# A change to a kernel

A Trainium2 kernel in raw Bass. Each change is traced through the code before it is run; then its result is given, and at the end why.

## The inputs

From the reference program:

~~~python
kernel_name = 'mk_conv_preact_d4_conv_nchw64_r2_cbf0e9'
~~~

The reference program's inputs, by name, type and shape:

~~~text
x: float32 [16, 32, 64, 64]
L0_conv_weight: float32 [32, 32, 6, 6]
L0_conv_bias: float32 [32]
L1_conv_offset_w: float32 [18, 32, 3, 3]
L1_conv_offset_b: float32 [18]
L1_conv_prelu_a: float32 [1]
L1_conv_dconv_w: float32 [32, 4, 3, 3]
L1_conv_dconv_b: float32 [32]
L2_conv_conv_w: float32 [4, 32, 32, 3, 3]
L2_conv_ds_w: float32 [32, 32, 1, 1]
L2_conv_bn_gamma: float32 [5, 32]
L2_conv_bn_beta: float32 [5, 32]
L2_conv_bn_mean: float32 [5, 32]
L2_conv_bn_var: float32 [5, 32]
L3_conv_W_conv: float32 [32, 32, 3, 3]
L3_conv_b_conv: float32 [32]
L3_conv_W_edge: float32 [32, 32]
L3_conv_W_att1: float32 [4, 32]
L3_conv_b_att1: float32 [4]
L3_conv_W_att2: float32 [32, 4]
L3_conv_b_att2: float32 [32]
~~~

## The kernel

This version passes the check below. Parts that the changes do not touch are left out, as marked.

~~~python
from contextlib import ExitStack
import concourse.bass as bass
from concourse import mybir
F32 = mybir.dt.float32
BF16 = mybir.dt.bfloat16
I32 = mybir.dt.int32
ALU = mybir.AluOpType
ACT = mybir.ActivationFunctionType
AX = mybir.AxisListType
N, C, H, W = 16, 32, 64, 64
STRIPS = 4
P = STRIPS * C
RS = H // STRIPS
PIX = RS * W
HALF = PIX // 2
PR, PW = RS + 2, W + 2
TAPS = 9
CORNERS = 4
FREQ = 6
TR, TC = RS // 4, W // 4
NT = TR * TC
SUB = PIX // 128
Q = STRIPS * SUB
OFFC = 2 * TAPS
PARTS = 8
JB = Q // PARTS
IDX = 4
# ... lines 28 to 38 stand in the diff
WQ = 4
WT = WIN // WQ
ROWS = 2 * PAIRS + WIN
# ... lines 42 to 48 left out
A_DVE = ["moments0", "spread0", "norm0", "freqs", "inverse", "x1", "moments1", "spread1", "norm1", "offsets_read",
         "index", "selectors", "weights", "hats"]
A_PE = (["mean0", "var0"] + [f"freq{a}" for a in range(FREQ)] + ["mean1", "var1", "offconva"]
        + [f"patch{j}" for j in PATCH_ORDER[0]] + ["offconvb"] + [f"patch{j}" for j in PATCH_ORDER[1]]
        + ["offsets", "coords"])
A_ACT = (["std0"] + [f"freq{a}" for a in range(FREQ)] + ["conv", "std1", "windows", "offconva"]
# ... lines 55 to 60 left out
         "std3", "edgea", "edgeb", "squeeze", "excite"]
V_BIAS0, V_BIASD, V_GAMMA, V_BETA, V_MEAN, V_VAR, V_BIAS3, V_ATT2 = 0, 1, 2, 7, 12, 17, 22, 23
NVEC = 24
# ... lines 64 to 72 stand in the diff
    return isinstance(n, int) and n == 0
class Events:
    def __init__(self, sem, names):
        self.sem, self.names = sem, names
    def at(self, n, name):
        return n * len(self.names) + self.names.index(name) + 1
class Chain:
    def __init__(self, eng, sem):
        self.eng, self.sem, self.n = eng, sem, 0
    def add(self, ins):
        self.n += 1
        ins.then_inc(self.sem, 1)
        return self.n
    def upto(self, n):
        self.eng.wait_ge(self.sem, n)
    def join(self):
        self.eng.wait_ge(self.sem, self.n)
    def step(self, ins):
        self.add(ins)
        self.join()
# ... lines 93 to 97 left out
def schedule(eng, chain, slot, prepare=None):
# ... lines 99 to 113 left out
def build(nc, x, w0, w1off, w1d, w2t, w2n, wds, w3t, w3e, watt1, watt2, vecs, off_bias, prelu_a, batt1, out):
    with ExitStack() as ctx:
        def sb(name, shape, dt=F32):
            return ctx.enter_context(nc.sbuf_tensor(name, shape, dt))
        def psum(name, shape):
            return ctx.enter_context(nc.psum_tensor(name, shape, F32))
# ... lines 120 to 129 stand in the diff
        one_col = sb("one_col", [P, 1])
        minus_row = sb("minus_row", [P, 1])
        group_mask = sb("group_mask", [P, 8])
        vec = sb("vec", [P, NVEC])
# ... lines 134 to 136 left out
        w_freq = sb("w_freq", [P, FREQ * FREQ, STRIPS, C])
        w_off = sb("w_off", [P, TAPS, STRIPS, OFFC])
        w_dconv = sb("w_dconv", [P, CHUNKS, 8, 4])
        w_dense = sb("w_dense", [P, DT, 8, 4])
# ... lines 141 to 151 left out
        x1_next = sb("x1_next", [P, PIX])
# ... lines 153 to 157 left out
        w_next = sb("w_next", [P, Q, GTAPS, CORNERS])
        idx_next = sb("idx_next", [P, Q * GTAPS], I32)
        bn_a = sb("bn_a", [P, 2, 6])
        mv_a = sb("mv_a", [P, 8])
        ring = [sb(f"ring{j}", [P, 2, gathers(j), PATCH]) for j in range(JB)]
        idx_part = sb("idx_part", [P, IDX, JB * GTAPS], I32)
        w_cur = sb("w_cur", [P, Q, GTAPS, CORNERS])
        row_in = [sb(f"row_in{b}", [P, PAIRS, HALF]) for b in range(2)]
        select = [sb(f"select{b}", [P, PAIRS, HALF]) for b in range(2)]
        col_hat = [sb(f"col_hat{b}", [P, WT, HALF]) for b in range(2)]
# ... lines 168 to 174 stand in the diff
        xn_c = sb("xn_c", [P, PR, PW])
        act_c = sb("act_c", [P, PR, PW], BF16)
# ... lines 177 to 181 left out
        pool_c = sb("pool_c", [P, 4])
        hidden = sb("hidden", [4, 1])
# ... lines 184 to 190 stand in the diff
        off_in = sem("off_in")
        vec_in = sem("vec_in")
# ... lines 193 to 202 left out
        a_dve, a_pe, a_act = Events(sem("a_dve"), A_DVE), Events(sem("a_pe"), A_PE), Events(sem("a_act"), A_ACT)
# ... lines 204 to 221 left out
        tile_weighed = sem("tile_weighed")
        dense_folded = sem("dense_folded")
# ... lines 224 to 231 stand in the diff
        c_flat = wino_c[:].rearrange("p r b c -> p (r b c)")
        t_flat = wino_t[:].rearrange("p a b -> p (a b)")
        v_flat = wino_v[:].rearrange("p a r b c -> p (a r b c)")
        wino_y = c_flat[:, 0:16 * NT].rearrange("p (w r t) -> p w r t", w=4, r=4)
        off_rows = c_flat[0:STRIPS * OFFC, 0:PIX]
        windows = v_flat[:, 0:2 * (PIX + W)].rearrange("p (d x) -> p d x", d=2)
        assert 8 * Q * TAPS == FREQ * FREQ * NT
        off_t, cell = (t_flat[:, i * 2 * Q * TAPS:(i + 1) * 2 * Q * TAPS].rearrange("p (d q k) -> p d q k", d=2, k=TAPS)
                       for i in range(2))
# ... lines 241 to 248 stand in the diff
        zeros = values[:, 0, 0, 0:4].rearrange("p k c -> p (k c)")
        inner_a = xn_a[:, 1:RS + 1, 1:W + 1]
        inner_c = xn_c[:, 1:RS + 1, 1:W + 1]
        inner_act = act_c[:, 1:RS + 1, 1:W + 1]
        def rows(t):
            return t.rearrange("p (r w) -> p r w", w=W)
        raw = work_c[:].rearrange("p s f -> p (s f)")
        raw0 = stage[:].rearrange("p q k c -> p (q k c)")[:, 0:FREQ * FREQ * C]
# ... lines 257 to 274 left out
        def _(sp):
# ... lines 276 to 285 left out
            def halo(t, done):
                sp.dma_start(t[C:P, 0, 1:W + 1], t[0:P - C, RS, 1:W + 1]).then_inc(done, 16)
                sp.dma_start(t[0:P - C, RS + 1, 1:W + 1], t[C:P, 1, 1:W + 1]).then_inc(done, 16)
# ... lines 289 to 306 left out
            def load_rows(n, s):
                g, e = divmod(s, DT)
                lo, cols = dense_tap(e) * (H * W) + g * HALF, dense_cols(e)
                part = coord_table[bass.ds((n % 2) * ROWS, ROWS), lo:lo + cols]
# ... lines 311 to 318 left out
            def load_cols(n, s):
                g, e = divmod(s, DT)
                lo, cols = dense_tap(e) * (H * W) + g * HALF, dense_cols(e)
                part = coord_table[bass.ds((n % 2) * ROWS, ROWS), lo:lo + cols]
# ... lines 323 to 339 left out
            def a(n, s):
                if s == 0 and not known_zero(n):
                    sp.wait_ge(a_dve.sem, a_dve.at(n - 1, "x1"))
                    load_x(n)
                if s == 3:
                    sp.wait_ge(a_dve.sem, a_dve.at(n, "norm0"))
                    halo(xn_a, halo_a)
                    if known_zero(n):
                        load_later()
                if s == 18:
                    sp.wait_ge(a_dve.sem, a_dve.at(n, "norm1"))
                    halo(xn_a, halo_a)
                if s in (20, 22):
                    r = (s - 20) // 2
                    sp.wait_ge(a_act.sem, a_act.at(n, f"patch{PATCH_ORDER[r][-1]}"))
                    sp.dma_start(table[bass.ds((n % 2) * (H * W), H * W), :].rearrange("(q r p) f -> r p q f", r=2, p=P)[r],
                                 stage[:].rearrange("p q k c -> p q (k c)")).then_inc(table_out, 16)
                if s == 28:
                    sp.wait_ge(a_dve.sem, a_dve.at(n, "hats"))
                    sp.dma_start(coord_table[bass.ds((n % 2) * ROWS, ROWS), :].rearrange("r (a p) -> a r p", p=P),
                                 coords_t).then_inc(coords_out, 16)
                    load_image(n)
            def c(n, s):
                if s == 4:
                    sp.wait_ge(c_dve.sem, c_dve.at(n, "norm2"))
                    halo(xn_c, halo_c)
                if s in (8, 11, 14):
                    sp.wait_ge(c_dve.sem, c_dve.at(n, f"relu{(s - 8) // 3}"))
                    halo(act_c, halo_c)
                if s == 21:
                    sp.wait_ge(c_dve.sem, c_dve.at(n, "norm3"))
                    halo(xn_c, halo_c)
                if s == 26:
                    sp.wait_ge(c_dve.sem, c_dve.at(n, "out"))
                    for k in range(STRIPS):
                        sp.dma_start(out[bass.ds(n, 1), :, k * RS:(k + 1) * RS, :].rearrange("n c r w -> (n c) (r w)"),
                                     y_out[k * C:(k + 1) * C, :]).then_inc(out_stored, 16)
            def slot(n, s):
                if live(n + (s + 1) // SLOTS):
# ... lines 379 to 388 stand in the diff
        @block.gpsimd
        def _(pool):
# ... lines 391 to 394 left out
            chain.step(nc.gpsimd.memset(same_channel[:], 0.0))
            nc.gpsimd.affine_select(out=ident[:], in_=zeros, compare_op=ALU.not_equal, fill=1.0, base=0,
                                    pattern=[[-1, P]], channel_multiplier=1).then_inc(idents_ready, 1)
            sc = same_channel[:].rearrange("p (s c) -> p s c", c=C)
            for s in range(STRIPS):
                chain.step(nc.gpsimd.affine_select(out=sc, in_=sc, compare_op=ALU.not_equal, fill=1.0 / STRIPS,
                                                   base=-s * C, pattern=[[0, STRIPS], [-1, C]], channel_multiplier=1))
            nc.gpsimd.memset(eps_col[:], EPS).then_inc(idents_ready, 1)
# ... lines 403 to 409 stand in the diff
                chain.step(nc.gpsimd.iota(minus_row[ps], pattern=[[0, 1]], base=0, channel_multiplier=-1,
                                          allow_small_or_imprecise_dtypes=True))
# ... lines 412 to 418 left out
            with pool.Fori(0, N) as n:
                with pool.Fori(0, PARTS // IDX) as quad:
                    pool.wait_ge(table_out, n * 32 + 32)
                    for h in range(IDX):
                        pool.wait_ge(idx_placed, n * PARTS + quad * IDX + (h + 1))
                        for j in range(JB):
                            pool.wait_ge(weighted, freed)
                            pool.reg_add(freed, freed, 1)
                            for k in range(gathers(j)):
# ... lines 428 to 431 left out
                                ).then_inc(gathered[(h % 2) * JB + j], 16)
        @block.scalar
        def _(act):
# ... lines 435 to 437 left out
            for s in range(STRIPS):
                ps = slice(s * C, (s + 1) * C)
                nc.scalar.copy(w_freq[ps, :, s, :], raw0[ps, :].rearrange("p (f o) -> p f o", o=C)).then_inc(prep_act, 1)
            act.wait_ge(idents_ready, 2)
            act.wait_ge(vec_in, 16 * (2 * STRIPS + 1))
            nc.scalar.activation(prep_small[:, 0:5], vec[:, V_VAR:V_VAR + 5], ACT.Sqrt, bias=eps_col[:]
                                 ).then_inc(prep_act, 1)
            def prepare_rest():
                act.wait_ge(prep_pe, 1)
                nc.scalar.copy(w_down[:], ps_c[:, 0, 0:P]).then_inc(prep_act, 1)
# ... lines 448 to 454 stand in the diff
                act.wait_ge(row_in_in[s % 2], (n * (SLOTS // 2) + s // 2 + 1) * 32)
                if not known_zero(n) or s >= 2:
                    act.wait_ge(rows_made, (u - 1) * WT)
                sel = select[s % 2][:, :, 0:cols]
                nc.scalar.activation(sel, row_in[s % 2][:, :, 0:cols], ACT.Abs, bias=minus_row[:]).then_inc(row_in_read, 1)
                act.wait_ge(row_in_read, u + 1)
                nc.scalar.activation(sel, sel, ACT.Relu, bias=one_col[:], scale=-1.0).then_inc(select_made, 1)
            def place_image(n):
                act.wait_ge(image_in, (n + 1) * (16 * 2 * PAIRS))
                if not known_zero(n):
                    act.wait_ge(rows_made, n * (SLOTS * WT))
                last = PAIRS * WIN * C - 2 * C
                nc.scalar.copy(image_flat[:, 0:last], image_next[:, 0:last]).then_inc(image_ready, 1)
                nc.scalar.copy(image_flat[0:H, last:], image_next[0:H, last:]).then_inc(image_ready, 1)
            def turn(n, g, k):
                part = n * PARTS + g
                act.wait_ge(turned, part * CHUNKS + (k + 1))
# ... lines 472 to 492 stand in the diff
                    nc.scalar.activation(mv_a[:, 4:5], ps_a[:, 0, 1:2], ACT.Sqrt, bias=eps_col[:]).then_inc(a_act.sem, 1)
                if s in (10, 11):
                    for f in range(3 * (s - 10), 3 * (s - 9)):
                        act.wait_ge(a_pe.sem, a_pe.at(n, f"freq{f}"))
                        nc.scalar.copy(wino_m[:, f, :], ps_a[:, f % 2, 0:FREQ * NT]).then_inc(a_act.sem, 1)
                if s == 16:
                    act.wait_ge(a_dve.sem, a_dve.at(n, "inverse"))
                    dst = x1_next[:].rearrange("p (t r c w) -> p w r t c", t=TR, r=4, c=TC, w=4)
                    src = wino_y.rearrange("p w r (t c) -> p w r t c", c=TC)
                    for y in range(4):
                        if y == 3:
                            chain.join()
                        ins = nc.scalar.activation(dst[:, y], src[:, y], ACT.Identity, bias=vec[:, V_BIAS0:V_BIAS0 + 1])
                        if y < 3:
                            chain.add(ins)
                    ins.then_inc(a_act.sem, 1)
                if s == 18:
                    act.wait_ge(a_pe.sem, a_pe.at(n, "var1"))
                    nc.scalar.activation(mv_a[:, 4:5], ps_a[:, 0, 1:2], ACT.Sqrt, bias=eps_col[:]).then_inc(a_act.sem, 1)
                if s == 19:
                    act.wait_ge(halo_a, n * 64 + 64)
                    act.wait_ge(a_dve.sem, a_dve.at(n, "norm1"))
# ... lines 515 to 524 left out
                if s == 25:
                    act.wait_ge(a_dve.sem, a_dve.at(n, "index"))
                    place(n, 0)
                    place(n, 1)
                if s == 26:
                    act.wait_ge(a_pe.sem, a_pe.at(n, "coords"))
                    nc.scalar.copy(turned_in.rearrange("p d s -> p (d s)"), ps_a[:, 0, 0:3 * P]).then_inc(a_act.sem, 1)
            def off_rows_of(n, h):
                act.wait_ge(a_pe.sem, a_pe.at(n, "offconv" + "ab"[h]))
                nc.scalar.activation(off_rows[:, h * HALF:(h + 1) * HALF], ps_a[0:STRIPS * OFFC, 0], ACT.Identity,
                                     bias=offb[:]).then_inc(a_act.sem, 1)
# ... lines 536 to 546 left out
            def affine_half(n, name, i, h):
                act.wait_ge(c_pe.sem, c_pe.at(n, name + "ab"[h]))
                nc.scalar.activation(t_c[:, h * HALF:(h + 1) * HALF] if i < 4 else t_d[:, h * HALF:(h + 1) * HALF],
                                     ps_c[:, h], ACT.Identity, bias=bn_bias[:, i:i + 1],
                                     scale=bn_scale[:, i:i + 1]).then_inc(c_act.sem, 1)
            def c(n, s):
                if s == 4:
                    act.wait_ge(c_pe.sem, c_pe.at(n, "var2"))
                    nc.scalar.activation(mv_c[:, 4:5], ps_c[:, 0, 1:2], ACT.Sqrt, bias=eps_col[:]).then_inc(c_act.sem, 1)
                if s in (5, 6):
                    if s == 5:
                        act.wait_ge(out_stored, (n + 1) * (16 * STRIPS))
                    affine_half(n, "conv0", 0, s - 5)
                if s == 7:
                    affine(n, "down", 4)
                if s in (9, 12, 15):
                    affine(n, f"conv{s // 3 - 2}", s // 3 - 2)
                if s == 21:
                    act.wait_ge(c_pe.sem, c_pe.at(n, "var3"))
                    nc.scalar.activation(mv_c[:, 4:5], ps_c[:, 0, 1:2], ACT.Sqrt, bias=eps_col[:]).then_inc(c_act.sem, 1)
                if s in (23, 24):
                    h = s - 23
                    act.wait_ge(c_pe.sem, c_pe.at(n, "edge" + "ab"[h]))
                    nc.scalar.activation(t_c[:, h * HALF:(h + 1) * HALF], ps_c[:, h], ACT.Identity, bias=bias3[:],
                                         accum_out=pool_c[:, h:h + 1]).then_inc(c_act.sem, 1)
                if s == 25:
                    act.wait_ge(c_pe.sem, c_pe.at(n, "squeeze"))
                    nc.scalar.activation(hidden[:], ps_c[0:4, 0, 0:1], ACT.Relu, bias=b_att1[:],
                                         scale=1.0 / (H * W)).then_inc(c_act.sem, 1)
                    act.wait_ge(c_pe.sem, c_pe.at(n, "excite"))
                    nc.scalar.activation(attn[:], ps_c[:, 1, 0:1], ACT.Sigmoid, bias=vec[:, V_ATT2:V_ATT2 + 1]
                                         ).then_inc(c_act.sem, 1)
            def slot(n, s):
                g, e = divmod(s, DT)
                before = (n, g - 1) if g > 0 else (n - 1, PARTS - 1)
                if s == 0 and live(n):
                    place_image(n)
                if live(n + (s + 1) // SLOTS):
                    make_select(n + (s + 1) // SLOTS, (s + 1) % SLOTS)
                if e == 0:
# ... lines 587 to 602 stand in the diff
            v = nc.vector
            chain = Chain(dve, dve_chain)
# ... lines 605 to 608 left out
            chain.join()
# ... lines 610 to 612 left out
            def prepare_rest():
# ... lines 614 to 643 left out
                for s in range(STRIPS):
                    ps = slice(s * C, (s + 1) * C)
# ... lines 646 to 656 left out
                for s in range(STRIPS):
                    ps = slice(s * C, (s + 1) * C)
# ... lines 659 to 687 left out
            stt = v.scalar_tensor_tensor
# ... lines 689 to 721 left out
            def a(n, s):
                cols = [xn_a[:, :, j:j + 4 * TC - 3:4] for j in range(FREQ)]
# ... lines 724 to 754 left out
                if s == 9:
                    chain.join()
                    sums(rws, temps(TR * FREQ * TC, FREQ * TC),
                               [wino_v[:, a_].rearrange("p r b c -> p r (b c)") for a_ in range(FREQ)]).then_inc(a_dve.sem, 1)
                if s == 12:
                    dve.wait_ge(a_act.sem, a_act.at(n, f"freq{FREQ - 1}"))
# ... lines 761 to 767 left out
                if s == 15:
                    chain.join()
                    inverse_tail(my, temps(4 * NT, NT), y).then_inc(a_dve.sem, 1)
                if s == 16:
                    dve.wait_ge(a_act.sem, a_act.at(n, "conv"))
                    v.tensor_tensor(x1_next[:], x1_next[:], x0[:], ALU.add).then_inc(a_dve.sem, 1)
                    dve.wait_ge(a_dve.sem, a_dve.at(n, "x1"))
                    moments(x1_next, bn_a, mv_a, a_dve.sem)
# ... lines 776 to 781 left out
                if s == 23:
                    dve.wait_ge(a_pe.sem, a_pe.at(n, "offsets"))
                    for h in range(2):
                        for d in range(2):
                            if h * 2 + d == 3:
                                chain.join()
                            src = ps_a[:, h, 0:4 * STRIPS * OFFC].rearrange("p (j s d k) -> p j s d k", j=4, s=STRIPS, d=2)
                            dst = off[:, d].rearrange("p (s j) k -> p j s k", j=SUB)[:, 4 * h:4 * h + 4]
                            ins = v.tensor_copy(dst, src[:, :, :, d, :])
                            if h * 2 + d < 3:
                                chain.add(ins)
                    ins.then_inc(a_dve.sem, 1)
                    dve.wait_ge(vec_in, 16 * (2 * STRIPS + 1))
                    dve.wait_ge(a_dve.sem, a_dve.at(n, "offsets_read"))
# ... lines 796 to 802 stand in the diff
                    chain.step(v.tensor_scalar(t_, o_, ROUND, ROUND, ALU.add, ALU.subtract))
                    chain.step(v.tensor_tensor(c_, t_, o_, ALU.is_gt))
                    chain.step(v.tensor_tensor(c_, t_, c_, ALU.subtract))
                    chain.step(v.tensor_scalar(c_, c_, 0.0, float(H - 1), ALU.max, ALU.min))
                    chain.step(stt(hat[:, 0, 0], cell[:, 0], float(W), cell[:, 1], ALU.mult, ALU.add))
                    if not known_zero(n):
                        dve.wait_ge(idx_placed, n * PARTS)
                    chain.step(v.tensor_scalar(idx_next[:].rearrange("p (q k) -> p q k", k=GTAPS),
                                               hat[:, 0, 0, :, 0:GTAPS], base_row[:], None, ALU.add))
# ... lines 812 to 824 stand in the diff
                    lo = hat[:, 0].rearrange("p d q k -> p (d q k)")
                    hi = hat[:, 1].rearrange("p d q k -> p (d q k)")
                    chain.add(v.tensor_scalar(hi, t_, 0.0, None, ALU.max))
                    chain.step(v.tensor_scalar(lo, t_, -1.0, 1.0, ALU.mult, ALU.add))
                    chain.step(stt(lo, t_, 1.0, lo, ALU.add, ALU.min))
                    for i in range(CORNERS):
                        if i == CORNERS - 1:
                            chain.join()
                        ins = v.tensor_tensor(w_next[:, :, :, i], hat[:, i // 2, 0, :, 0:GTAPS],
# ... lines 834 to 836 left out
                    ins.then_inc(a_dve.sem, 1)
# ... lines 838 to 846 left out
                if s == 28:
# ... lines 848 to 853 left out
                    v.tensor_scalar(coords_t[:, 2 * PAIRS:], coords_t[:, 2 * PAIRS:], 1.0, 1.0, ALU.min, ALU.subtract
                                    ).then_inc(a_dve.sem, 1)
            def add_conv(n):
                dve.wait_ge(conv_saved, (n + 1) * PARTS)
                v.tensor_tensor(x2[:], conv_out[:], x1_cur[:], ALU.add).then_inc(x2_ready, 1)
            def weigh_tile(n, s, t):
                tile, cols = (n * SLOTS + s) * WT + t, dense_cols(s % DT)
                if t == 0:
                    dve.wait_ge(col_hat_in[s % 2], (n * (SLOTS // 2) + s // 2 + 1) * (16 * WQ))
                dve.wait_ge(rows_made, tile + 1)
                hat_t = col_hat[s % 2][:, t, 0:cols]
                v.tensor_tensor(hat_t, ps_r[:, (s + t) % 2, 0:cols], hat_t, ALU.mult).then_inc(tile_weighed, 1)
            def gathered_tile(g, j):
                return ring[j][:, g % 2]
            def weigh_corners(n, g, j):
# ... lines 869 to 875 stand in the diff
                tile = gathered_tile(g, j)
                return chain.add(v.tensor_tensor(tile[:, :, 0:2 * C], tile[:, :, 0:2 * C], tile[:, :, 2 * C:], ALU.add))
            def add_columns(n, g, j):
                part, tile = n * PARTS + g, gathered_tile(g, j)
                if not known_zero(n) or g >= 2:
                    dve.wait_ge(turned, (part - 1) * CHUNKS)
                v.tensor_tensor(values[:, g % 2, j, 0:gathers(j), :], tile[:, :, 0:C], tile[:, :, C:2 * C], ALU.add
# ... lines 883 to 889 stand in the diff
                        dve.wait_ge(weighted, m * Q + RING)
                    chain.step(v.tensor_copy(w_cur[:], w_next[:]))
                if live(n):
                    weigh_tile(n, s, 0)
                if live(m):
                    k = weigh_corners(m, g, j)
                if live(n):
                    weigh_tile(n, s, 1)
                if live(m):
                    chain.upto(k)
                    k = add_rows(g, j)
                if live(n):
                    weigh_tile(n, s, 2)
# ... lines 903 to 908 stand in the diff
                chain.add(v.tensor_scalar(t, t, M, M, ALU.add, ALU.subtract))
            def to_relu(dst, state, tmp):
                chain.step(v.tensor_scalar(tmp, state, HT_SCALE / RELU_SCALE, M, ALU.mult, ALU.add))
                return v.tensor_scalar(dst, rows(tmp), M, None, ALU.subtract)
            def c(n, s):
                tc_, td_, dn, st = t_c, t_d, int_down, int_state
                if s == 2:
                    add_conv(n)
                    dve.wait_ge(x2_ready, n + 1)
# ... lines 918 to 982 left out
                if s == 22:
                    dve.wait_ge(halo_c, n * 160 + 160)
                    dve.wait_ge(c_dve.sem, c_dve.at(n, "norm3"))
                    chain.step(v.tensor_tensor(rows(td_), xn_c[:, 0:RS, 1:W + 1], xn_c[:, 2:RS + 2, 1:W + 1],
                                               ALU.subtract))
                    stt(td_, td_, -1.0, td_, ALU.mult, ALU.max).then_inc(c_dve.sem, 1)
                if s == 26:
                    dve.wait_ge(c_act.sem, c_act.at(n, "excite"))
# ... lines 991 to 1006 stand in the diff
            dve.wait_ge(idents_ready, 2)
            dve.wait_ge(grid_ready, 1)
# ... lines 1009 to 1011 left out
        def _(pe):
            mm = nc.tensor.matmul
# ... lines 1014 to 1019 left out
            def mean(e_dve, e_pe, n, which, mv, ps):
                pe.wait_ge(e_dve.sem, e_dve.at(n, "moments" + which))
                mm(ps[:, 0, 0:1], same_channel[:], mv[:, 0:1], start=True, stop=True).then_inc(e_pe.sem, 1)
            def var(e_dve, e_pe, n, which, mv, ps):
                pe.wait_ge(e_dve.sem, e_dve.at(n, "spread" + which))
                mm(ps[:, 0, 1:2], same_channel[:], mv[:, 3:4], start=True, stop=True).then_inc(e_pe.sem, 1)
            def flat_w(w, k):
                return w[:, k].rearrange("p s c -> p (s c)")
            def a_stats(n, s):
                if s == 2:
                    if not known_zero(n):
                        pe.wait_ge(a_act.sem, a_act.at(n - 1, "coords"))
                    mean(a_dve, a_pe, n, "0", mv_a, ps_a)
                if s == 3:
                    var(a_dve, a_pe, n, "0", mv_a, ps_a)
                if s == 17:
                    mean(a_dve, a_pe, n, "1", mv_a, ps_a)
                if s == 18:
                    var(a_dve, a_pe, n, "1", mv_a, ps_a)
            def a_convs(n, s):
                if s in (10, 11):
                    if s == 10:
                        pe.wait_ge(a_dve.sem, a_dve.at(n, "freqs"))
                    for f in range(3 * (s - 10), 3 * (s - 9)):
                        if f >= 2:
                            pe.wait_ge(a_act.sem, a_act.at(n, f"freq{f - 2}"))
                        for b_ in range(FREQ):
                            ins = mm(ps_a[:, f % 2, b_ * NT:(b_ + 1) * NT], flat_w(w_freq, f * FREQ + b_),
                                     wino_v[:, f, :, b_, :], start=True, stop=True)
                        ins.then_inc(a_pe.sem, 1)
                if s == 19:
                    pe.wait_ge(halo_a, n * 64 + 64)
                    pe.wait_ge(a_dve.sem, a_dve.at(n, "norm1"))
                    off_conv(n, 0)
                if s == 20:
                    pe.wait_ge(a_act.sem, a_act.at(n, "windows"))
                    patches(n, 0)
                if s == 21:
                    pe.wait_ge(a_act.sem, a_act.at(n, f"patch{PATCH_ORDER[0][2]}"))
                    off_conv(n, 1)
                if s == 22:
                    patches(n, 1)
                if s == 23:
                    pe.wait_ge(a_act.sem, a_act.at(n, f"patch{PATCH_ORDER[1][-1]}"))
                    for j in range(SUB):
                        ins = nc.tensor.transpose(ps_a[:, j // 4, (j % 4) * STRIPS * OFFC:(j % 4 + 1) * STRIPS * OFFC],
                                                  off_rows[:, j * P:(j + 1) * P], ident[0:STRIPS * OFFC, 0:STRIPS * OFFC])
                    ins.then_inc(a_pe.sem, 1)
                if s == 26:
                    pe.wait_ge(a_dve.sem, a_dve.at(n, "selectors"))
                    for d in range(3):
                        ins = nc.tensor.transpose(ps_a[:, 0, d * P:(d + 1) * P],
                                                  sel_next[:, d].rearrange("p i q -> p (i q)"), ident[:])
                    ins.then_inc(a_pe.sem, 1)
            def off_conv(n, h):
                for k in range(TAPS):
                    r0, dx = h * (RS // 2) + k // 3, k % 3
                    ins = mm(ps_a[0:STRIPS * OFFC, 0], w_off[:, k].rearrange("p s o -> p (s o)"),
                             xn_a[:, r0:r0 + RS // 2, dx:dx + W], start=(k == 0), stop=(k == TAPS - 1))
                ins.then_inc(a_pe.sem, 1)
            def patches(n, r):
                for i, j in enumerate(PATCH_ORDER[r]):
# ... lines 1082 to 1087 left out
                    for k in range(CORNERS):
                        dy, dx = k // 2, k % 2
                        p0 = j * P + dy * W
                        ins = nc.tensor.transpose(ps_a[:, (i + r) % 2, k * P:(k + 1) * P], windows[:, dx, p0:p0 + P],
                                                  ident[:])
                    ins.then_inc(a_pe.sem, 1)
            def row_tile(n, s, t):
                tile, cols = (n * SLOTS + s) * WT + t, dense_cols(s % DT)
                if t == 0:
                    if s == 0:
                        pe.wait_ge(image_ready, n * 2 + 2)
                    pe.wait_ge(select_made, n * SLOTS + s + 1)
                if not known_zero(n) or s > 0 or t == 2:
                    pe.wait_ge(tile_weighed, tile - 1)
                for m in range(PAIRS):
                    ins = mm(ps_r[:, (s + t) % 2, 0:cols], image[:, m, t], select[s % 2][:, m, 0:cols], start=(m == 0),
                             stop=(m == PAIRS - 1))
# ... lines 1105 to 1123 stand in the diff
                    ins = nc.tensor.transpose(ps_t[:, j * P:(j + 1) * P],
                                              values[:, g % 2, j, 4 * k:4 * k + 4].rearrange("p k c -> p (k c)"), ident[:])
# ... lines 1126 to 1139 stand in the diff
                    r0 = h * (RS // 2) + dy
                    ins = mm(ps_c[:, h], flat_w(w, k0 + k), t[:, r0:r0 + RS // 2, dx:dx + W], start=(k == 0),
                             stop=(k == TAPS - 1 and extra is None))
                if extra is not None:
                    ins = mm(ps_c[:, h], w_edge[:].rearrange("p s c -> p (s c)"), extra[:, h * HALF:(h + 1) * HALF],
                             start=False, stop=True)
                ins.then_inc(c_pe.sem, 1)
            def c_stats(n, s):
                if s == 3:
                    mean(c_dve, c_pe, n, "2", mv_c, ps_c)
                if s == 4:
                    var(c_dve, c_pe, n, "2", mv_c, ps_c)
                if s == 20:
                    mean(c_dve, c_pe, n, "3", mv_c, ps_c)
                if s == 21:
                    var(c_dve, c_pe, n, "3", mv_c, ps_c)
            def c_convs(n, s):
                if s == 5:
                    pe.wait_ge(c_dve.sem, c_dve.at(n, "norm2"))
                    pe.wait_ge(halo_c, n * 160 + 32)
                if s in (5, 6):
                    conv(n, "conv0", xn_c, w_sign0, 0, s - 5)
                if s == 7:
                    for h in range(2):
                        pe.wait_ge(c_act.sem, c_act.at(n, "conv0" + "ab"[h]))
                        mm(ps_c[:, h], w_down[:], xn_c[:, 1 + h * (RS // 2):1 + (h + 1) * (RS // 2), 1:W + 1], start=True,
                           stop=True).then_inc(c_pe.sem, 1)
                if s in (9, 12, 15):
                    i = s // 3 - 2
                    pe.wait_ge(c_act.sem, c_act.at(n, "downb" if i == 1 else f"conv{i - 1}b"))
                    pe.wait_ge(c_dve.sem, c_dve.at(n, f"relu{i - 1}"))
                    pe.wait_ge(halo_c, n * 160 + 32 * (i + 1))
                    for h in range(2):
                        conv(n, f"conv{i}", act_c, w_signs, (i - 1) * TAPS, h)
                if s == 23:
                    pe.wait_ge(c_dve.sem, c_dve.at(n, "edges"))
                if s in (23, 24):
                    conv(n, "edge", xn_c, w_edge_conv, 0, s - 23, t_d)
                if s == 25:
                    pe.wait_ge(c_act.sem, c_act.at(n, "edgeb"))
                    mm(ps_c[0:4, 0, 0:1], w_att1[:], pool_c[:, 0:1], start=True, stop=False)
                    mm(ps_c[0:4, 0, 0:1], w_att1[:], pool_c[:, 1:2], start=False, stop=True).then_inc(c_pe.sem, 1)
                    pe.wait_ge(c_act.sem, c_act.at(n, "squeeze"))
# ... lines 1183 to 1195 stand in the diff
                        if e == DT - 1 and t == 0:
# ... lines 1197 to 1206 stand in the diff
                        for k in range(CHUNKS):
                            fold(n, g, k)
# ... lines 1209 to 1246 left out
~~~

## The check

Each version is built for the chip and then run in the instruction-level simulator with its race detector on. The run must end, and the outputs must be finite and agree with the reference within bounds. A version can fail by a data race, a semaphore race, a deadlock, NaN or inf, wrong values, a read of memory that it has not written, or a refusal by the build. The simulator fills memory that was never written with NaN and refuses most reads of bytes that still belong to an earlier tile.

## Change 1, to the kernel above

~~~diff
--- before.py
+++ after.py
@@ -28,11 +28,13 @@
 RING = 2 * JB
 PATCH = CORNERS * C
 CONVS = 4
-DT = 4
+DT = 3
 EXTRA = 2
 GTAPS = TAPS - DT + 1
 CHUNKS = (GTAPS + 3) // 4
 SLOTS = PARTS * DT
+STEPS = 32
+SELT = 4
 GW = 11
 WIN = GW + 1
 PAIRS = 3
@@ -64,9 +66,15 @@
 def gathers(j):
     return GTAPS - (j < EXTRA)
 def dense_tap(e):
-    return DT - 1 - e
+    return SELT - 1 - e
+def dense_blocks(e):
+    return EXTRA if e == DT - 1 else JB
 def dense_cols(e):
-    return (EXTRA if e == DT - 1 else JB) * 128
+    return dense_blocks(e) * 128
+def block_at(g, j):
+    return j * PARTS + g
+def steps(s):
+    return range(s * STEPS // SLOTS, (s + 1) * STEPS // SLOTS)
 def live(n):
     return not isinstance(n, int) or 0 <= n < N
 def known_zero(n):
@@ -120,10 +128,10 @@
         def sem(name):
             return ctx.enter_context(nc.semaphore(name))
         table = nc.dram_tensor("patch_table", [2 * H * W, PATCH], F32).ap()
-        coord_table = nc.dram_tensor("coord_table", [1 + 2 * ROWS, DT * H * W], F32).ap()[1:, :]
+        coord_table = nc.dram_tensor("coord_table", [1 + 2 * ROWS, SELT * H * W], F32).ap()[1:, :]
         ident = sb("ident", [P, P])
         same_channel = sb("same_channel", [P, P])
-        grid_y = sb("grid_y", [P, Q, TAPS])
+        grid_y = sb("grid_y", [P, Q, 3])
         grid_x = sb("grid_x", [P, TAPS])
         base_row = sb("base_row", [P, 1])
         eps_col = sb("eps_col", [P, 1])
@@ -168,7 +176,6 @@
         image = sb("image", [P, PAIRS, WT, P])
         values = sb("values", [P, 2, JB, 4 * CHUNKS, C])
         samples = sb("samples", [P, CHUNKS, HALF])
-        y_parts = sb("y_parts", [P, HALF])
         conv_out = sb("conv_out", [P, PIX])
         x1_cur = sb("x1_cur", [P, PIX])
         x2 = sb("x2", [P, PIX])
@@ -184,7 +191,7 @@
         attn = sb("attn", [P, 1])
         ps_a = psum("ps_a", [P, 2, HALF])
         ps_t = psum("ps_t", [P, HALF])
-        ps_y = psum("ps_y", [P, HALF])
+        ps_y = psum("ps_y", [P, P])
         ps_r = psum("ps_r", [P, 2, HALF])
         ps_c = psum("ps_c", [P, 2, HALF])
         w_freq_in = sem("w_freq_in")
@@ -224,8 +231,6 @@
         turned = sem("turned")
         copied = sem("copied")
         folded = sem("folded")
-        y_copied = sem("y_copied")
-        y_summed = sem("y_summed")
         conv_saved = sem("conv_saved")
         x2_ready = sem("x2_ready")
         wino_m = wino_v[:].rearrange("p a r b c -> p a (r b c)")
@@ -241,8 +246,8 @@
         hat = t_flat[:, 4 * Q * TAPS:].rearrange("p (u d q k) -> p u d q k", u=2, d=2, k=TAPS)
         off = c_flat[:, 0:2 * Q * TAPS].rearrange("p (d q k) -> p d q k", d=2, k=TAPS)
         turned_in = c_flat[:, 576:576 + 3 * P].rearrange("p (d s) -> p d s", d=3)
-        sel_next = c_flat[:, 960:960 + 3 * DT * Q].rearrange("p (d i q) -> p d i q", d=3, i=DT)
-        assert DT * Q == P and ROWS * P == FREQ * TR * FREQ * TC
+        sel_next = c_flat[:, 960:960 + 3 * SELT * Q].rearrange("p (d i q) -> p d i q", d=3, i=SELT)
+        assert SELT * Q == P and ROWS * P == FREQ * TR * FREQ * TC
         coords_t = v_flat.rearrange("p (r s) -> p r s", s=P)
         image_next = t_flat[:, 0:PAIRS * WIN * C]
         image_flat = image[:].rearrange("p m t f -> p (m t f)")
@@ -379,10 +384,11 @@
                     load_cols(n + (s + 1) // SLOTS, (s + 1) % SLOTS)
                 if live(n + (s + 2) // SLOTS):
                     load_rows(n + (s + 2) // SLOTS, (s + 2) % SLOTS)
-                if live(n + 1):
-                    a(n + 1, s)
-                if live(n - 1):
-                    c(n - 1, s)
+                for x_ in steps(s):
+                    if live(n + 1):
+                        a(n + 1, x_)
+                    if live(n - 1):
+                        c(n - 1, x_)
             sp.wait_ge(zeroed, 5)
             schedule(sp, Chain(sp, None), slot)
             sp.wait_ge(out_stored, 16 * STRIPS * (N + 1))
@@ -403,7 +409,7 @@
             pool.wait_ge(idents_ready, 2)
             for half in range(2):
                 ps = slice(half * W, half * W + W)
-                chain.step(nc.gpsimd.iota(grid_y[ps], pattern=[[2, Q], [1, 3], [0, 3]], base=half - 1,
+                chain.step(nc.gpsimd.iota(grid_y[ps], pattern=[[2, Q], [1, 3]], base=half - 1,
                                           channel_multiplier=0, allow_small_or_imprecise_dtypes=True))
                 chain.step(nc.gpsimd.iota(grid_x[ps], pattern=[[0, 3], [1, 3]], base=-1,
                                           channel_multiplier=1, allow_small_or_imprecise_dtypes=True))
@@ -448,7 +454,8 @@
             def place(n, g):
                 if not known_zero(n) or g >= IDX:
                     act.wait_ge(weighted, (n * PARTS + g - 3) * JB + RING)
-                nc.scalar.copy(idx_part[:, g % IDX, :], idx_next[:, g * (JB * GTAPS):(g + 1) * (JB * GTAPS)]
+                nc.scalar.copy(idx_part[:, g % IDX, :].rearrange("p (j k) -> p j k", k=GTAPS),
+                               idx_next[:].rearrange("p (j g k) -> p g j k", g=PARTS, k=GTAPS)[:, g]
                                ).then_inc(idx_placed, 1)
             def make_select(n, s):
                 u, cols = n * SLOTS + s, dense_cols(s % DT)
@@ -472,21 +479,13 @@
                 if not known_zero(n) or g > 0:
                     act.wait_ge(folded, (part - 1) * CHUNKS + (k + 1))
                 nc.scalar.copy(samples[:, k, :], ps_t[:]).then_inc(copied, 1)
-            def copy_y(n, g):
-                part = n * PARTS + g
-                act.wait_ge(folded, (part + 1) * CHUNKS)
-                act.wait_ge(dense_folded, (part + 1) * (DT * WT))
-                if not known_zero(n) or g > 0:
-                    act.wait_ge(y_summed, part)
-                nc.scalar.copy(y_parts[:], ps_y[:]).then_inc(y_copied, 1)
             def save_conv(n, g):
                 part = n * PARTS + g
                 if g == 0 and not known_zero(n):
                     act.wait_ge(x2_ready, n)
-                act.wait_ge(y_summed, part + 1)
-                strip = slice((g // 2) * C, (g // 2 + 1) * C)
-                nc.scalar.activation(conv_out[strip, (g % 2) * HALF:(g % 2 + 1) * HALF], ps_t[strip, :], ACT.Identity,
-                                     bias=vec[strip, V_BIASD:V_BIASD + 1], scale=float(STRIPS)).then_inc(conv_saved, 1)
+                act.wait_ge(folded, (part + 1) * CHUNKS)
+                nc.scalar.activation(conv_out[:, g * P:(g + 1) * P], ps_y[:], ACT.Identity,
+                                     bias=vec[:, V_BIASD:V_BIASD + 1]).then_inc(conv_saved, 1)
             def a(n, s):
                 if s == 3:
                     act.wait_ge(a_pe.sem, a_pe.at(n, "var0"))
@@ -587,16 +586,15 @@
                     if live(n) and g < PARTS - 2:
                         place(n, g + 2)
                     if live(before[0]):
-                        copy_y(*before)
-                if e == 1 and live(before[0]):
-                    save_conv(*before)
-                if e == 3 and live(n):
+                        save_conv(*before)
+                if e == DT - 1 and live(n):
                     for k in range(CHUNKS):
                         turn(n, g, k)
-                if live(n + 1):
-                    a(n + 1, s)
-                if live(n - 1):
-                    c(n - 1, s)
+                for x_ in steps(s):
+                    if live(n + 1):
+                        a(n + 1, x_)
+                    if live(n - 1):
+                        c(n - 1, x_)
             schedule(act, chain, slot, prepare_rest)
         @block.vector
         def _(dve):
@@ -796,7 +794,8 @@
                     chain.step(v.tensor_scalar(t_, o_, 0.0, slope[:], ALU.min, ALU.mult))
                     chain.step(stt(o_, o_, 0.0, t_, ALU.max, ALU.add))
                 if s == 24:
-                    chain.add(v.tensor_tensor(off[:, 0], grid_y[:], off[:, 0], ALU.add))
+                    rows_y = off[:, 0].rearrange("p q (y x) -> p q y x", y=3)
+                    chain.add(v.tensor_tensor(rows_y, grid_y[:][:, :, :, None].to_broadcast([P, Q, 3, 3]), rows_y, ALU.add))
                     chain.step(v.tensor_tensor(off[:, 1], grid_x[:][:, None, :].to_broadcast([P, Q, TAPS]), off[:, 1],
                                                ALU.add))
                     chain.step(v.tensor_scalar(o_, o_, -1.0, float(H), ALU.max, ALU.min))
@@ -812,13 +811,21 @@
                     v.tensor_scalar(base_row[:], base_row[:], -1.0, float(H * W), ALU.mult, ALU.add
                                     ).then_inc(a_dve.sem, 1)
                 if s == 25:
-                    first = TAPS - DT
-                    chain.add(v.tensor_copy(sel_next[:, 0], off[:, 0].rearrange("p q k -> p k q")[:, first:TAPS]))
-                    chain.step(v.tensor_scalar(sel_next[:, 2], cell[:, 1].rearrange("p q k -> p k q")[:, first:TAPS],
-                                               1.0 / GW, -0.5 + 0.5 / GW, ALU.mult, ALU.add))
+                    by_part = lambda t: t.rearrange("p (j g) k -> p k g j", g=PARTS)[:, TAPS - SELT:TAPS]
+                    to = [sel_next[:, d].rearrange("p i (g j) -> p i g j", j=JB) for d in range(3)]
+                    for i in range(SELT):
+                        chain.add(v.tensor_copy(to[0][:, i], by_part(off[:, 0])[:, i]))
+                        chain.add(v.tensor_scalar(to[2][:, i], by_part(cell[:, 1])[:, i], 1.0 / GW, -0.5 + 0.5 / GW, ALU.mult,
+                                                  ALU.add))
+                    chain.join()
                     chain.step(v.tensor_scalar(sel_next[:, 2], sel_next[:, 2], ROUND, ROUND, ALU.add, ALU.subtract))
-                    stt(sel_next[:, 1], sel_next[:, 2], -float(GW), off[:, 1].rearrange("p q k -> p k q")[:, first:TAPS],
-                        ALU.mult, ALU.add).then_inc(a_dve.sem, 1)
+                    for i in range(SELT):
+                        if i == SELT - 1:
+                            chain.join()
+                        ins = stt(to[1][:, i], to[2][:, i], -float(GW), by_part(off[:, 1])[:, i], ALU.mult, ALU.add)
+                        if i < SELT - 1:
+                            chain.add(ins)
+                    ins.then_inc(a_dve.sem, 1)
                 if s == 26:
                     dve.wait_ge(a_dve.sem, a_dve.at(n, "selectors"))
                     chain.step(v.tensor_tensor(t_, o_, c_, ALU.subtract))
@@ -869,7 +876,7 @@
                 taps = gathers(j)
                 dve.wait_ge(gathered[(g % 2) * JB + j], n * (16 * taps * (PARTS // 2)) + (g // 2 + 1) * 16 * taps)
                 tile = gathered_tile(g, j).rearrange("p k (m c) -> p (k m) c", c=C)
-                wts = w_cur[:, g * JB + j, 0:taps].rearrange("p k m -> p (k m)")[:, :, None].to_broadcast(
+                wts = w_cur[:, block_at(g, j), 0:taps].rearrange("p k m -> p (k m)")[:, :, None].to_broadcast(
                     [P, taps * CORNERS, C])
                 return chain.add(v.tensor_tensor(tile, tile, wts, ALU.mult))
             def add_rows(g, j):
@@ -883,7 +890,7 @@
                                 ).then_inc(weighted, 1)
             def b(n, s):
                 g, e = divmod(s, DT)
-                m, g, j = (n, g, e + 1) if e < JB - 1 else (n, g + 1, 0) if g < PARTS - 1 else (n + 1, 0, 0)
+                m, g, j = (n, g, e + 2) if e < DT - 1 else (n, g + 1, 0) if g < PARTS - 1 else (n + 1, 0, 0)
                 if s == SLOTS - 1 and live(m):
                     dve.wait_ge(a_dve.sem, a_dve.at(m, "weights"))
                     if live(n):
@@ -903,6 +910,10 @@
                 if live(m):
                     chain.upto(k)
                     add_columns(m, g, j)
+                if live(m) and e == DT - 1:
+                    chain.upto(weigh_corners(m, g, 1))
+                    chain.upto(add_rows(g, 1))
+                    add_columns(m, g, 1)
             M = ROUND
             def to_int(t):
                 chain.step(v.tensor_scalar(t, t, 127.0, -127.0, ALU.min, ALU.max))
@@ -991,16 +1002,15 @@
                     stt(y_out, tc_, attn[:], x3, ALU.mult, ALU.add).then_inc(c_dve.sem, 1)
             def slot(n, s):
                 b(n, s)
-                if live(n + 1):
-                    a(n + 1, s)
-                if live(n - 1):
-                    c(n - 1, s)
-                if s == 3 and live(n):
-                    if not known_zero(n):
-                        dve.wait_ge(x2_ready, n)
-                    chain.add(v.tensor_copy(x1_cur[:], x1_next[:]))
+                for x_ in steps(s):
                     if live(n + 1):
-                        chain.join()
+                        a(n + 1, x_)
+                    if live(n - 1):
+                        c(n - 1, x_)
+                    if x_ == 3 and live(n):
+                        if not known_zero(n):
+                            dve.wait_ge(x2_ready, n)
+                        chain.step(v.tensor_copy(x1_cur[:], x1_next[:]))
             dve.wait_ge(off_in, 16 * STRIPS)
             diagonal(w_off, raw_off.rearrange("p (k o) -> p k o", o=OFFC))
             chain.join()
@@ -1105,19 +1115,21 @@
                 ins.then_inc(rows_made, 1)
             def fold_dense(n, s):
                 g, e = divmod(s, DT)
-                part, cols = n * PARTS + g, dense_cols(e)
                 if e == 0 and (not known_zero(n) or g > 0):
-                    pe.wait_ge(y_copied, part)
+                    pe.wait_ge(conv_saved, n * PARTS + g)
                 for t in range(WT):
                     pe.wait_ge(tile_weighed, (n * SLOTS + s) * WT + t + 1)
-                    mm(ps_y[(t + 1) * C:(t + 2) * C, 0:cols], w_dense[:, dense_tap(e)].rearrange("p g o -> p (g o)"),
-                       col_hat[s % 2][:, t, 0:cols], start=(e == 0), stop=(e == DT - 1)).then_inc(dense_folded, 1)
+                    for j in range(dense_blocks(e)):
+                        ins = mm(ps_y[j * C:(j + 1) * C, :],
+                                 w_dense[:, DT - 1 - e].rearrange("p g o -> p (g o)"),
+                                 col_hat[s % 2][:, t, j * P:(j + 1) * P], start=(e == 0 and t == 0), stop=False)
+                    ins.then_inc(dense_folded, 1)
             def turn(n, g, k):
                 part = n * PARTS + g
                 if k == 0:
                     pe.wait_ge(weighted, part * JB + (RING + JB))
                     if not known_zero(n) or g > 0:
-                        pe.wait_ge(conv_saved, part)
+                        pe.wait_ge(copied, part * CHUNKS)
                 else:
                     pe.wait_ge(copied, part * CHUNKS + k)
                 for j in range(JB):
@@ -1126,14 +1138,11 @@
                 ins.then_inc(turned, 1)
             def fold(n, g, k):
                 pe.wait_ge(copied, (n * PARTS + g) * CHUNKS + (k + 1))
-                mm(ps_y[0:C, :], w_dconv[:, k].rearrange("p g o -> p (g o)"), samples[:, k, :], start=(k == 0),
-                   stop=(k == CHUNKS - 1)).then_inc(folded, 1)
-            def sum_y(n, g):
-                part = n * PARTS + g
-                pe.wait_ge(y_copied, part + 1)
-                pe.wait_ge(copied, (part + 1) * CHUNKS)
-                mm(ps_t[(g // 2) * C:(g // 2 + 1) * C, :], same_channel[:, 0:C], y_parts[:], start=True, stop=True
-                   ).then_inc(y_summed, 1)
+                for j in range(JB):
+                    ins = mm(ps_y[j * C:(j + 1) * C, :],
+                             w_dconv[:, k].rearrange("p g o -> p (g o)"), samples[:, k, j * P:(j + 1) * P], start=False,
+                             stop=(k == CHUNKS - 1))
+                ins.then_inc(folded, 1)
             def conv(n, name, t, w, k0, h, extra=None):
                 for k in range(TAPS):
                     dy, dx = k // 3, k % 3
@@ -1183,13 +1192,6 @@
                     mm(ps_c[:, 1, 0:1], w_att2[:], hidden[:], start=True, stop=True).then_inc(c_pe.sem, 1)
             def slot(n, s):
                 g, e = divmod(s, DT)
-                before = (n, g - 1) if g > 0 else (n - 1, PARTS - 1)
-                if live(n + 1):
-                    a_stats(n + 1, s)
-                if live(n - 1):
-                    c_stats(n - 1, s)
-                if e == 1 and live(before[0]):
-                    sum_y(*before)
                 if live(n):
                     for t in range(WT):
                         row_tile(n, s, t)
@@ -1197,10 +1199,15 @@
                             turn(n, g, 0)
                     if e == DT - 1:
                         turn(n, g, 1)
-                if live(n + 1):
-                    a_convs(n + 1, s)
-                if live(n - 1):
-                    c_convs(n - 1, s)
+                for x_ in steps(s):
+                    if live(n + 1):
+                        a_stats(n + 1, x_)
+                    if live(n - 1):
+                        c_stats(n - 1, x_)
+                    if live(n + 1):
+                        a_convs(n + 1, x_)
+                    if live(n - 1):
+                        c_convs(n - 1, x_)
                 if live(n):
                     fold_dense(n, s)
                     if e == DT - 1:
~~~

### Trace

**Step 1, the hunks.**
- Constants: DT 4→3, so GTAPS=7, CHUNKS=2, SLOTS=24. STEPS=32 and SELT=4 are new.
- Helpers: `dense_tap`=3−e, `dense_blocks`, `block_at`=8j+g, `steps`.
- Buffers: `coord_table` takes SELT, `grid_y` becomes [P,Q,3], `y_parts` goes, `ps_y` becomes [P,P].
- Semaphores `y_copied` and `y_summed` go. `sel_next` is sized by SELT.
- SP, ACT, DVE and PE slots run `for x_ in steps(s)`.
- Pool: the `grid_y` iota loses an axis.
- ACT: strided `place`; `copy_y` is removed; `save_conv` reads `ps_y`.
- DVE: broadcast add of the grid, selectors in part order, `block_at`, a second tile at e=2, `x1_cur` copy at step 3.
- PE: `fold_dense` and `fold` write one quadrant per j; `turn` waits on `copied`; `sum_y` is removed; stats follow the row tiles.

**Step 2, taps.** `gathers` gives 6,6,7,7. Dense e=0,1 covers all blocks with taps 8,7 (coord index 3,2, with base tap 5). e=2 covers j=0,1 with tap 6 (index 1). That makes 6+3 and 7+2, nine each. `w_dense[:, DT-1-e]` is 2,1,0, hence taps 8,7,6 if the omitted weight load starts at TAPS−DT. The preparation of `w_dense` and `w_dconv` is left out.

**Step 3, pixel order.** SUB=PARTS=8, so q=8·strip+sub, and `block_at(g,j)` is strip j, sub g. `place` reads `(j g k)` at g, giving j,k order, and the index part holds 28 columns. Selectors are stored as `(g j)`, so coord column `g*HALF + j*128` is the right block. Output strip j sits at partitions 32j, columns `g*P:(g+1)*P`, the layout of `conv_out`. The old `scale=STRIPS` undid the 1/4 in `same_channel`. Both are gone from the way to `conv_out`, and the bias stays per partition. All consistent.

**Step 4, grid.** Row = 2q + half − 1 + y. `to_broadcast([P,Q,3,3])` repeats over x, and k=3y+x matches `(y x)`. There are three free dims, and both inputs start at partition 0. The next op is a `chain.step`, whose join covers the preceding add.

**Step 5, selectors.** The writes into to[0] and to[2] are added, then joined. The rounding is stepped. The last of four `stt` is preceded by a join, so its increment of `selectors` also stands for the first three. The region 960..1344 is clear of `off` (0..576).

**Step 6, accumulation in ps_y.** Does a start erase a partial sum? Starts occur only at e=0, t=0, once for each j. The Trainium skill's PSUM page limits the clearing to bank × written quadrants, and j=0..3 are four different quadrants. t=1,2, e=1, e=2 and the folds all use start=False on the same 128 columns. The folds come after `fold_dense(e=2)` on PE. M is 32, so the whole quadrant is written. K is 128 rows in each matmul. Every element was started before any accumulate.

**Step 7, reuse of ps_y.** `fold_dense` at e=0 waits `conv_saved >= part`. `save_conv` waits `folded >= (part+1)*2`. The dropped `dense_folded` wait: the dense matmuls precede the folds on PE, and the TensorE page states that matmuls complete in program order. Part 0 needs no save; part 1 needs 1; part 127 needs 127. Closed by `pe.wait_ge(conv_saved, n * PARTS + g)`.

**Step 8, ps_t and samples.** Turn k=0 waits `copied >= 2·part`, and k=1 waits 2·part+1. `ps_t` has no other user in the loop now. ACT waits `folded >= (part-1)*2+(k+1)` before overwriting `samples[:,k]`. Both orders hold.

**Step 9, DVE order.** e=0 does j=2, e=1 does j=3, and e=2 does the next part's j=0 and then j=1. The helper calls use the reassigned g. `weighted` rises in the order 0,1,2,3, as Pool expects. Does `w_cur` change too soon? At s=23 the wait is `m*Q+RING`; image n's last tile was done at s=22, so it can be met. For part 0 of image 0, slot 23 of n=−1 does j=0,1. `values` of part p needs `turned >= 2(p-1)`; at e=2 of part g this asks for parts up to g−1, turned in earlier slots. `chain.upto` orders multiply, row add and column add.

**Step 10, steps.** `steps(0)`=0, `steps(1)`=1, `steps(2)`=2,3, `steps(3)`=4, `steps(20)`=26,27, `steps(21)`=28, `steps(23)`=30,31. Each is run once and in order. Step 25 is slot 19. `place(n,0)` and `place(n,1)` need old parts 4 and 5 weighted, done by slot 16, and old part 7 was placed in slot 15. Weights come before slot 23. Coordinates go out at slot 21 and row loads for the next image start at slot 22.

**Step 11, a cycle?** PE runs row tiles, turns, steps, folds. DVE tile work of slot s needs row tiles of slot s, which precede the PE stats. ACT turns need PE turns, also before the steps. ACT `save_conv` needs the folds of the previous slot. Within one step, the stats-then-convs order on PE is the old one. `save_conv(n,0)` at slot 3 waits `x2_ready >= n`, raised at DVE step 2 in slot 2. That add waits for `conv_saved` of part 7, done at slot 0. No cycle in the printed lines. The body of `schedule`, which places `prepare_rest`, is left out.

**Step 12, parity.** SLOTS=24 is even, so s%2 buffers and the //2 counts carry over images. 72 tiles is even, so `(s+t)%2` alternates in `ps_r`.

**Step 13, x1_cur.** The copy at step 3 follows `x2_ready >= n`, and it is stepped before step 16 rewrites `x1_next`. `conv_out` part 0 also waits for x2. Ordered.

**Step 14, space.** Ring +4096 B, weights +1024, indices +192, `y_parts` −2048, `grid_y` −768, `w_dense` −128: +2368 B per partition. The total cannot be formed. `ps_y` is 512 B in front of `ps_r`. If the allocator packed PSUM without bank alignment, `ps_r[:,0]` would cross a bank. The Trainium skill does not say how the raw allocator aligns, so this stays a residual risk.

**Step 15, weighing.** No fault follows from the printed lines. The riskiest access is the shared accumulation in `ps_y`, closed by `start=(e == 0 and t == 0)` with the `conv_saved` wait. Residual risks are PSUM placement, SBUF space and the omitted preparation. The forecast is that it passes.

Verdict before the run: it passes the check (chance of passing: 75 in 100).

### Result

The version passed the check. It also gave the right result on a Trainium2 chip.

## Why change 1 passed

A near version failed with a data race:

~~~text
PsumBankConflict: PSUM bank conflict (core 0): PE WRITE(ps_y) and the earlier Activation READ(ps_y) both use PSUM bank 3, partitions 0-31, and nothing orders them: the earlier instruction is Activation instruction #51 and engine PE is only synchronized with Activation instructions through #47.
Prior Instruction I-2150 : ACT Activation wait:S[folded]>=2 out=[dt.float32@conv_out_set:[[1024, 128], [1, 128]]] in=[dt.float32@ps_y_set:[[512, 128], [1, 128]], dt.float32@vec_set+1:[[24, 128], [1, 1]], 1, 0] func=ActivationFunctionType.Identity  update:S[conv_saved]++1
[cut]
~~~

From that version to this one:

~~~diff
--- before.py
+++ after.py
@@ -192,5 +192,5 @@
         ps_a = psum("ps_a", [P, 2, HALF])
         ps_t = psum("ps_t", [P, HALF])
-        ps_y = psum("ps_y", [P, HALF])
+        ps_y = psum("ps_y", [P, P])
         ps_r = psum("ps_r", [P, 2, HALF])
         ps_c = psum("ps_c", [P, 2, HALF])
@@ -485,5 +485,5 @@
                     act.wait_ge(x2_ready, n)
                 act.wait_ge(folded, (part + 1) * CHUNKS)
-                nc.scalar.activation(conv_out[:, g * P:(g + 1) * P], ps_y[:, (g % 2) * P:(g % 2 + 1) * P], ACT.Identity,
+                nc.scalar.activation(conv_out[:, g * P:(g + 1) * P], ps_y[:], ACT.Identity,
                                      bias=vec[:, V_BIASD:V_BIASD + 1]).then_inc(conv_saved, 1)
             def a(n, s):
@@ -1116,10 +1116,10 @@
             def fold_dense(n, s):
                 g, e = divmod(s, DT)
-                if e == 0 and (not known_zero(n) or g >= 2):
-                    pe.wait_ge(conv_saved, n * PARTS + g - 1)
+                if e == 0 and (not known_zero(n) or g > 0):
+                    pe.wait_ge(conv_saved, n * PARTS + g)
                 for t in range(WT):
                     pe.wait_ge(tile_weighed, (n * SLOTS + s) * WT + t + 1)
                     for j in range(dense_blocks(e)):
-                        ins = mm(ps_y[j * C:(j + 1) * C, (g % 2) * P:(g % 2 + 1) * P],
+                        ins = mm(ps_y[j * C:(j + 1) * C, :],
                                  w_dense[:, DT - 1 - e].rearrange("p g o -> p (g o)"),
                                  col_hat[s % 2][:, t, j * P:(j + 1) * P], start=(e == 0 and t == 0), stop=False)
@@ -1140,5 +1140,5 @@
                 pe.wait_ge(copied, (n * PARTS + g) * CHUNKS + (k + 1))
                 for j in range(JB):
-                    ins = mm(ps_y[j * C:(j + 1) * C, (g % 2) * P:(g % 2 + 1) * P],
+                    ins = mm(ps_y[j * C:(j + 1) * C, :],
                              w_dconv[:, k].rearrange("p g o -> p (g o)"), samples[:, k, j * P:(j + 1) * P], start=False,
                              stop=(k == CHUNKS - 1))
~~~

The easiest break was reuse of `ps_y`. Part g's four quadrant outputs share one bank. ACT's `save_conv` reads all 128 partitions of it while PE may already be starting part g+1. Here `fold_dense` at e=0 runs `pe.wait_ge(conv_saved, n * PARTS + g)`, so part 1 needs one save and part 127 needs 127. Each save waits `folded >= (part + 1) * CHUNKS`. PE therefore writes only after the previous read, and ACT reads only after the last fold.

The near version alternated columns `(g % 2) * P` and waited for `n * PARTS + g - 1`. For image 0 it did so only when `g >= 2`, so part 1 had no wait. The bytes were disjoint but the bank was not. The message names the ACT read with `wait:S[folded]>=2`, which is part 0's save, against a PE write to partitions 0-31 of bank 3. That write is likely part 1's j=0 matmul; the message does not print it.

The rule is in the message and on the PSUM page: accesses from two engines to one bank and quadrant must be ordered, whichever columns they use. The page reports error 1004 and wrong reads on trn2. The near version on the chip: not run.

The trace in hindsight. The forecast was right. Step 7 decided it: it took the `conv_saved` wait in both directions and counted 0, 1 and 127 correctly. Step 6 closed the companion risk, since starts occur only at e=0, t=0 in four separate quadrants. The recount agrees on 28 index columns, slot 19 for step 25, 72 tiles per image and +2368 B. Step 7 argued reuse of the buffer and never spelled out that different columns would not help. Steps 2, 11 and 14 left `w_dense` preparation, the body of `schedule`, total space and PSUM placement open. The pass, with the right result on the chip, settles these for this version.

To carry over. When a change lets one engine start the next part in a PSUM tensor while another still reads the last part, check that the wait covers the whole bank and quadrant, because alternating columns inside one bank gives no double buffer.
